# A change to a kernel

A Trainium2 kernel in raw Bass. Each change is traced through the code before it is run; then its result is given, and at the end why.

## The inputs

From the reference program:

~~~python
kernel_name = 'mk_xattn_ffn_d4_seqx_r8_65de11'
~~~

The reference program's inputs, by name, type and shape:

~~~text
x: float32 [2, 256, 512]
ctx_4096: float32 [2, 512, 512]
mask_1x1xSxS2_ff0: float32 [1, 1, 256, 512]
L0_xattn_x1_scale: float32 [1]
L0_xattn_x1_zp: float32 [1]
L0_xattn_x2_scale: float32 [1]
L0_xattn_x2_zp: float32 [1]
L0_ffn_qweight: int32 [8, 512, 16]
L0_ffn_lut4: float32 [512, 16]
L0_ffn_lut8: float32 [512, 256]
L0_ffn_bias: float32 [512]
L1_xattn_Wq_d: float32 [512, 64]
L1_xattn_W_qk: float32 [64, 512]
L1_xattn_Wkv_d: float32 [512, 32]
L1_xattn_Wv_u: float32 [32, 512]
L1_ffn_w_gate: float32 [1376, 512]
L1_ffn_w_up: float32 [1376, 512]
L1_ffn_w_down: float32 [512, 1376]
L1_ffn_s_gate: float32 [1]
L1_ffn_s_up: float32 [1]
L1_ffn_s_down: float32 [1]
L2_xattn_q_proj_w: float32 [4096, 512]
L2_xattn_k_proj_w: float32 [1024, 512]
L2_xattn_v_proj_w: float32 [1024, 512]
L2_xattn_o_proj_w: float32 [512, 4096]
L2_xattn_q_norm_w: float32 [128]
L2_xattn_k_norm_w: float32 [128]
L2_ffn_router_weight: float32 [64, 512]
L2_ffn_router_bias: float32 [64]
L2_ffn_expert_bias: float32 [64, 512]
L3_xattn_conv_w: float32 [1, 2, 7]
L3_xattn_bn_gamma: float32 [1]
L3_xattn_bn_beta: float32 [1]
L3_ffn_Wb: float32 [512, 512]
L3_ffn_bias: float32 [512]
L3_ffn_Wr: float32 [8, 512]
L3_ffn_A: float32 [8, 16, 512]
L3_ffn_Bm: float32 [8, 512, 16]
~~~

## The kernel

This version passes the check below. Parts that the changes do not touch are left out, as marked.

~~~python
from contextlib import ExitStack
import numpy as np
import concourse.bass as bass
from concourse import mybir
F32, BF16, I32, F32R = mybir.dt.float32, mybir.dt.bfloat16, mybir.dt.int32, mybir.dt.float32r
ALU = mybir.AluOpType
ACT = mybir.ActivationFunctionType
AX = mybir.AxisListType
P = 128
B, SEQ, D = 2, 256, 512
CTX = 512
TILES = B * SEQ // P
TPB = SEQ // P
KT = D // P
CTILES = B * CTX // P
# ... lines 16 to 18 left out
BANKS = 8
class Own:
    def __init__(self, engine, semaphore):
        self.engine, self.semaphore, self.count = engine, semaphore, 0
# ... lines 23 to 25 left out
    def wait(self):
        self.engine.wait_ge(self.semaphore, self.count)
class Core:
    def __init__(self, nc, stack):
        self.nc, self.stack, self.norms, self.turned, self.label = nc, stack, 0, 0, ""
        self.used, self.stale = [], []
        sb = self.sbuf
        self.x = sb("x", [P, TILES, D], F32)
        self.xn = sb("xn", [P, TILES, D], F32)
        self.xnT = sb("xnT", [P, KT, TILES * P], F32)
        self.ctxT = sb("ctxT", [P, KT, B * CTX], F32)
        self.ident = sb("ident", [P, P], F32)
# ... lines 38 to 45 left out
        self.bank = [stack.enter_context(nc.psum_tensor(f"bank{i}", [P, 512], F32)) for i in range(BANKS)]
        self.vown = Own(nc.vector, self.keep("vector_own"))
        self.pown = Own(nc.gpsimd, self.keep("gpsimd_own"))
        self.aown = Own(nc.scalar, self.keep("scalar_own"))
# ... lines 50 to 71 left out
    def keep(self, name):
        return self.stack.enter_context(self.nc.semaphore(name))
# ... lines 74 to 76 left out
def after(step, steps=1):
# ... lines 78 to 82 left out
        self.engine, self.semaphore, self.i, self.per, self.base, self.count = engine, semaphore, i, per, base, 0
# ... lines 84 to 86 left out
    def wait(self):
        value = self.base + self.count
        self.engine.wait_ge(self.semaphore, value if self.i is None else self.i * self.per + value)
class StepOwn:
    def __init__(self, engine, semaphore, step, per):
        self.engine, self.semaphore, self.step, self.per, self.count = engine, semaphore, step, per, 0
# ... lines 93 to 95 left out
    def wait(self):
        self.engine.wait_ge(self.semaphore, at(self.step, self.per, self.count))
# ... lines 98 to 109 left out
def norm_rows(k, n):
    v = k.nc.vector
    v.wait_ge(k.rstd_ready, n + 1)
    for t in range(TILES):
        v.tensor_scalar(k.xn[:, t, :], k.x[:, t, :], k.meanvar[:, t, 0:1], k.rstd[:, t:t + 1],
                        ALU.subtract, ALU.mult).then_inc(k.xn_ready, 1)
# ... lines 116 to 134 left out
def tile_norms_vector(k, n, ready=None):
    v, own = k.nc.vector, k.vown
# ... lines 137 to 149 left out
    def rows(t):
        v.wait_ge(k.tile_rstd, TILES * n + t + 1)
        v.tensor_scalar(k.xn[:, t, :], k.x[:, t, :], k.meanvar[:, t, 0:1], k.rstd[:, t:t + 1],
                        ALU.subtract, ALU.mult).then_inc(k.tile_xn, 1)
# ... lines 154 to 170 left out
    v, own = k.nc.vector, k.vown
# ... lines 172 to 176 left out
def tile_rows_vector(k, n, t):
    v = k.nc.vector
    v.wait_ge(k.tile_rstd, TILES * n + t + 1)
    v.tensor_scalar(k.xn[:, t, :], k.x[:, t, :], k.meanvar[:, t, 0:1], k.rstd[:, t:t + 1],
                    ALU.subtract, ALU.mult).then_inc(k.tile_xn, 1)
# ... lines 182 to 199 left out
        sb = lambda name, shape, dtype: k.sbuf("tw_" + name, shape, dtype, stack)
# ... lines 201 to 254 left out
def ternary_totals_tensor(k, bank):
    tw, pe = k.ternary, k.nc.tensor
    pe.wait_ge(tw.summed, len(tw.PIECES))
    pe.matmul(bank[:, 0:len(tw.PIECES)], k.ones[:, :], tw.total[:, :], start=True, stop=True).then_inc(tw.total_psum, 1)
# ... lines 259 to 263 left out
        last = k.vown(v.tensor_reduce(tw.sums[:, w:w + 1], bank[:, tw.FIRST_OF[w]:tw.FIRST_OF[w + 1]], AX.X, ALU.add))
# ... lines 265 to 311 left out
def layer0(k, dram):
# ... lines 313 to 321 left out
    with ExitStack() as s:
# ... lines 323 to 352 left out
        S_ = {x: k.sem(f"l0_{x}") for x in names}
        WT, C, X, Y, KEYS = k.bank[0:2], k.bank[2:4], k.bank[2:4], k.bank[4:8], (k.bank[1], k.bank[0])
        weight_bank = lambda o: (k.bank[0], k.bank[2], k.bank[3], k.bank[2])[o]
        with nc.Block(no_gpsimd_drain=True) as block:
# ... lines 357 to 370 left out
            def _(g):
# ... lines 372 to 374 left out
                g.memset(k.ident[:, :], 0.0).then_inc(S_["identity_zeroed"], 1)
# ... lines 376 to 411 left out
            def _(v):
# ... lines 413 to 451 left out
                v.tensor_tensor(diff[:, :, :], lut[:, :, 1::2], lut[:, :, 0::2], ALU.subtract).then_inc(S_["diff_ready"], 1)
# ... lines 453 to 466 left out
                for t in range(TILES):
                    v.wait_ge(S_["x_rectified"], t + 1)
                    v.tensor_scalar(k.xn[:, t, :], k.xn[:, t, :], 255.0, ROUND, ALU.min, ALU.add).then_inc(S_["x_rounded"], 1)
# ... lines 470 to 492 left out
                def update(t):
                    v.wait_ge(S_["ffn_psum"], t + 1)
                    v.tensor_tensor(k.x[:, t, :], Y[t][:, :], k.x[:, t, :], ALU.add).then_inc(S_["x_done"], 1)
                    v.wait_ge(S_["x_done"], t + 1)
# ... lines 497 to 500 left out
            def _(a):
# ... lines 502 to 558 left out
                a.copy(lw.wv[:, :], lw.raw_v[:, :]).then_inc(lw.wv_high, 1)
                for b in range(B):
                    a.wait_ge(lw.keys_psum, b + 1)
                    a.copy(lw.keysT[:, b, :], KEYS[b][:, :]).then_inc(lw.keys_high, 1)
# ... lines 563 to 568 left out
            def _(pe):
# ... lines 570 to 579 left out
                def columns(b):
# ... lines 581 to 659 left out
        self.high, self.low = k.keep("context_high"), k.keep("context_low")
def context_split(k):
    c, g = k.context, k.nc.gpsimd
    for f in range(KT):
        g.tensor_copy(c.parts[:, 0, f, :], k.ctxT[:, f, :]).then_inc(c.high, 1)
        g.wait_ge(c.high, f + 1)
        g.tensor_tensor(c.parts[:, 1, f, :], k.ctxT[:, f, :], c.parts[:, 0, f, :], ALU.subtract).then_inc(c.low, 1)
class LatentWeights:
    def __init__(self, k, stack):
        sb = lambda name, shape, dtype: k.sbuf("l1_" + name, shape, dtype, stack)
# ... lines 670 to 685 left out
def latent_weights_split(k):
# ... lines 687 to 690 left out
    g.tensor_tensor(lw.wqk[:, 1, :], lw.raw_qk[:, :], lw.wqk[:, 0, :], ALU.subtract).then_inc(lw.wqk_low, 1)
def layer1_attention(k, dram):
# ... lines 693 to 706 left out
    with ExitStack() as s:
# ... lines 708 to 718 left out
        k.flags = k.xn[:, 3, :].bitcast(BF16).rearrange("p (j c) -> p j c", j=2)
# ... lines 720 to 723 left out
        S_ = {x: k.sem(f"l1a_{x}") for x in names}
        S, T, O, Q, X = k.bank[0:3], k.bank[3:5], k.bank[5], k.bank[6], k.bank[7]
# ... lines 726 to 735 left out
        with nc.Block(no_gpsimd_drain=True) as block:
# ... lines 737 to 748 left out
            def _(pe):
# ... lines 750 to 775 left out
                def turn(u):
                    if u >= 2:
                        pe.wait_ge(S_["probsT_ready"], u - 1)
                    pe.wait_ge(S_["probs_ready"], u + 1)
                    for c in range(CPB):
                        last = pe.transpose(T[u % 2][:, c * P:(c + 1) * P], probs[:, u % 4, c * P:(c + 1) * P],
                                            k.ident[:, :])
                    last.then_inc(S_["probsT_psum"], 1)
# ... lines 784 to 946 left out
            def _(a):
# ... lines 948 to 958 left out
                def copy_turned(u):
# ... lines 960 to 964 left out
                    a.copy(probsT[:, u % 8, :, :], T[u % 2][:, :].rearrange("p (c q) -> p c q", c=CPB))\
                     .then_inc(S_["probsT_ready"], 1)
                def copy_mixed(t):
# ... lines 968 to 970 left out
                    a.copy(mixedT[:, :], O[:, :]).then_inc(S_["mixedT_ready"], 1)
# ... lines 972 to 993 left out
def layer1_ffn(k, dram):
# ... lines 995 to 997 left out
    I, IT, TAIL, wscale = INNER, IT1, TAIL1, tw.wscale
# ... lines 999 to 1001 left out
    with ExitStack() as s:
# ... lines 1003 to 1027 left out
        half = lambda h: slice(h * TPB, (h + 1) * TPB)
        G, U, T, O = k.bank[0:2], k.bank[2:4], k.bank[4:6], k.bank[6:8]
        with nc.Block(no_gpsimd_drain=True) as block:
# ... lines 1031 to 1048 left out
            def _(a):
                def x4T_copy(t):
                    a.wait_ge(x4T_psum, t + 1)
                    a.copy(x4T[:, :, t * P:(t + 1) * P],
                           T[t % 2][:, 0:256].bitcast(BF16).rearrange("p (f c) -> p f c", f=KT)).then_inc(x4T_ready, 1)
                for t in range(TILES):
                    a.wait_ge(k.tile_xn, TILES * n + t + 1)
                    a.activation(t1[:, t, :], k.xn[:, t, :], ACT.Abs, accum_out=beta[:, t:t + 1]).then_inc(beta_ready, 1)
                x4T_copy(0)
                x4T_copy(1)
                def x8T_copy(t):
                    for half, (first, last) in enumerate(((0, 8), (8, IT))):
                        a.wait_ge(x8T_psum, 2 * t + half + 1)
                        rows = P if half == 0 else TAIL
                        source = T[half][:, :].bitcast(BF16).rearrange("p (f c) -> p f c", f=8)
                        if half == 0:
                            a.copy(x8T[:, 0:8, t * P:(t + 1) * P], source).then_inc(x8T_ready, 1)
                        else:
                            k.aown(a.copy(x8T[:, 8:IT - 1, t * P:(t + 1) * P], source[:, 0:IT - 9, :]))
                            a.copy(x8T[0:TAIL, IT - 1, t * P:(t + 1) * P], source[0:TAIL, IT - 9, :])\
# ... lines 1069 to 1088 left out
            def _(v):
                own = k.vown
                tile_variance_vector(k, TILES - 1)
                def quantise4(h):
# ... lines 1093 to 1100 left out
                    for t in tiles:
                        own(v.tensor_scalar(t1[:, t, :], k.xn[:, t, :], SQRT7, binv[:, t:t + 1], ALU.mult, ALU.mult))
                    own.wait()
                    for t in tiles:
                        own(v.tensor_scalar(t1[:, t, :], t1[:, t, :], ROUND, ROUND, ALU.add, ALU.subtract))
# ... lines 1106 to 1137 left out
                def rounded(t):
                    own(v.tensor_scalar(inner[:, t % 2, :], inner[:, t % 2, :], ROUND, ROUND, ALU.add, ALU.subtract))
# ... lines 1140 to 1176 left out
            def _(pe):
                def turn4(t):
# ... lines 1179 to 1181 left out
                    for f in range(KT):
                        last = pe.transpose(T[t % 2][:, 0:256].bitcast(BF16)[:, f * P:(f + 1) * P],
# ... lines 1184 to 1187 left out
                def turn8(t):
                    pe.wait_ge(x8_ready, t + 1)
                    for f in range(IT):
# ... lines 1191 to 1194 left out
                        last = pe.transpose(T[half][:, :].bitcast(BF16)[0:rows, f % 8 * P:(f % 8 + 1) * P],
# ... lines 1196 to 1198 left out
                def gate_up(t):
                    pe.wait_ge(x4T_ready, t + 1)
                    for c, (c0, c1) in enumerate(CHUNKS):
# ... lines 1202 to 1207 left out
                        for w, bank, ready in ((GATE, G, gate_psum), (UP, U, up_psum)):
                            for f in range(KT):
                                last = pe.matmul(bank[i % 2][:, 0:c1 - c0], x4T[:, f, t * P:(t + 1) * P],
# ... lines 1211 to 1243 left out
        sb = lambda name, shape, dtype: k.sbuf("l2_" + name, shape, dtype, stack)
# ... lines 1245 to 1258 left out
def first_group_split(k):
# ... lines 1260 to 1263 left out
    for f in range(0, KT, 2):
        last = g.tensor_tensor(gw.wkv[:, 1, f:f + 2], gw.raw_kv[:, f:f + 2, :], gw.wkv[:, 0, f:f + 2], ALU.subtract)
# ... lines 1266 to 1269 left out
    for f in range(KT):
        last = g.tensor_tensor(gw.wq[:, 1, f], gw.raw_q[:, f, :], gw.wq[:, 0, f], ALU.subtract)
    last.then_inc(gw.q_low, 1)
def layer2_attention(k, dram):
    nc, n, gw = k.nc, k.tile_norms - 1, k.group_weights
    HEADS, GROUPS, HD, REP, GW = 32, GROUPS2, HD2, REP2, GW2
    STEPS = GROUPS * B
    UNITS = REP * TPB
    PAIRS = REP
    CHUNKS = 1 + TPB
    KV = CPB // 2
    COPIES = KV + TPB
# ... lines 1282 to 1294 stand in the diff
        wo = k.sbuf("wo2", [P, 2, REP, D], F32R, s)
        raw_o = gw.raw_q
        rows = k.xn
        k.flags = k.xn[:, 3, :].bitcast(BF16).rearrange("p (j c) -> p j c", j=2)
        masked = k.xnT[:, 0:2, :]
        spread = k.xnT[:, 2:4, :].rearrange("p f c -> p (f c)")
# ... lines 1301 to 1305 left out
        keysT = k.sbuf("keysT2", [P, 2, B * CTX], F32R, s)
        values = k.sbuf("values2", [P, 2, CTILES, HD], F32R, s)
        mask = k.sbuf("mask", [P, TPB, CTX], F32, s)
        weights = k.sbuf("norm_weights", [P, 2], F32, s)
        keyscale = weights
        probs = k.sbuf("probs2", [P, 3, CTX], F32, s)
# ... lines 1312 to 1320 left out
        S_ = {x: k.sem(f"l2a_{x}") for x in names}
        S, T, V, R, J = k.bank[0:2], k.bank[2:4], k.bank[4], k.bank[5], k.bank[6:8]
# ... lines 1323 to 1331 left out
        def turned(step, c):
            b, source = batch(step), R[:, :]
            if c == KEYS:
                return [keysT[:, part, b * CTX:(b + 1) * CTX] for part in range(2)], source
            return ([queriesT[:, part, :, c * P:(c + 1) * P] for part in range(2)],
                    source.rearrange("p (h q) -> p h q", h=REP))
        with nc.Block(no_gpsimd_drain=True) as block:
            @block.sync
            def _(sp):
# ... lines 1341 to 1368 left out
                with sp.Fori(0, STEPS // 2 - 1) as i:
                    run((i, 1))
                    run((i, 2))
                run((None, STEPS - 1), last=True)
# ... lines 1373 to 1376 left out
            def _(g):
                k.clear_stale()
                def kv_weights_low(step):
                    g.wait_ge(gw.kv_high, group(step) + 2)
                    g.tensor_tensor(wkv[:, 1], gw.raw_kv[:, :, :], wkv[:, 0], ALU.subtract).then_inc(gw.kv_low, 1)
                def q_weights_low(step):
                    g.wait_ge(gw.q_high, group(step) + 2)
                    g.tensor_tensor(wq[:, 1], gw.raw_q[:, :, :], wq[:, 0], ALU.subtract).then_inc(gw.q_low, 1)
                def o_weights_low(step, half):
                    heads = slice(half * REP // 2, (half + 1) * REP // 2)
                    if half == 0:
                        g.wait_ge(S_["o_high"], group(step) + 1)
                    g.tensor_tensor(wo[:, 1, heads], raw_o[:, heads], wo[:, 0, heads], ALU.subtract)\
# ... lines 1390 to 1400 left out
                def scale_heads(step, j):
                    heads = slice(2 * j, 2 * j + 2)
# ... lines 1403 to 1413 left out
                    g.tensor_tensor(headsT[:, 1, heads, :], mixed[:, heads, :], headsT[:, 0, heads, :], ALU.subtract)\
# ... lines 1415 to 1442 left out
                with g.Fori(0, STEPS // 2 - 1) as i:
                    run((i, 1))
                    run((i, 2))
                run((None, STEPS - 1), last=True)
                for j in range(2):
                    scale_heads((None, STEPS - 1), j)
            @block.tensor
            def _(pe):
# ... lines 1451 to 1472 left out
                def project_q(step, t, half):
# ... lines 1474 to 1478 left out
                    last = product((S if is_start(step) else J)[t][:, :],
                                   [[xnT2[:, a, f, token:token + P] for a in range(2)] for f in range(KT)],
# ... lines 1481 to 1497 left out
                def turn_rows(step, c):
# ... lines 1499 to 1502 left out
                    for h in range(REP):
                        last = pe.transpose(R[:, h * P:(h + 1) * P], rows[:, c, h * P:(h + 1) * P], k.ident[:, :])
                    last.then_inc(S_["rowsT_psum"], 1)
                def scores(step, u):
# ... lines 1507 to 1513 left out
                    product(S[u % 2][:, :], [[queriesT[:, a, h, token:token + P] for a in range(2)]],
                            [[keysT[:, x, b * CTX:(b + 1) * CTX] for x in range(2)]]).then_inc(S_["scores_psum"], 1)
                def turn_probs(step, u):
# ... lines 1517 to 1519 left out
                    for c in range(CPB):
                        last = pe.transpose(T[u % 2][:, c * P:(c + 1) * P], probs[:, u % 3, c * P:(c + 1) * P],
                                            k.ident[:, :])
# ... lines 1523 to 1576 left out
                start, final = (None, 0), (None, STEPS - 1)
                def turn_x(t):
# ... lines 1579 to 1581 left out
                    for f in range(KT):
                        last = pe.transpose(T[t % 2][:, f * P:(f + 1) * P], k.xn[:, t, f * P:(f + 1) * P], k.ident[:, :])
# ... lines 1584 to 1587 left out
                pe.wait_ge(k.context.low, KT)
# ... lines 1589 to 1606 left out
                with pe.Fori(0, STEPS // 2 - 1) as i:
# ... lines 1608 to 1615 left out
            def _(a):
# ... lines 1617 to 1619 left out
                def copy_kv(step, j):
                    a.wait_ge(S_["kv_psum"], at(step, KV, j + 1))
                    both = J[j][:, :].rearrange("p (r c) -> p r c", r=2)
                    a.copy(rows[:, KEYS, j * 2 * HD:(j + 1) * 2 * HD].rearrange("p (r c) -> p r c", r=2), both[:, :, 0:HD])
# ... lines 1624 to 1631 left out
                    a.copy(values[:, 0, r:r + 2, :], both[:, :, HD:2 * HD]).then_inc(S_["values_high"], 1)
                def copy_q(step, t):
                    source = (S if is_start(step) else J)[t]
                    a.wait_ge(S_["q_psum"], at(step, TPB, t + 1))
                    a.copy(rows[:, t, :], source[:, :])
# ... lines 1637 to 1640 left out
                def rowsT_high(step, c):
                    a.wait_ge(S_["rowsT_psum"], at(step, CHUNKS, TURNS.index(c) + 1))
                    (high, _), source = turned(step, c)
                    if c == KEYS:
                        a.activation(high, source, ACT.Copy, scale=keyscale[:, 0:1]).then_inc(S_["rowsT_high"], 1)
                    else:
                        a.copy(high, source).then_inc(S_["rowsT_high"], 1)
# ... lines 1648 to 1655 left out
                def probsT_high(step, u):
# ... lines 1657 to 1660 left out
                    a.copy(probsT[:, 0, p % 2, :, u % 2 * P:(u % 2 + 1) * P],
                           T[u % 2][:, :].rearrange("p (c q) -> p c q", c=CPB)).then_inc(S_["probsT_high"], 1)
                def copy_mixed(step, p):
                    a.wait_ge(S_["mix_psum"], at(step, PAIRS, p + 1))
                    a.wait_ge(S_["heads_low"], headed(after(step, -1), p // 2 + 1))
                    a.copy(mixed[:, p, :], V[:, 0:SEQ]).then_inc(S_["mix_copied"], 1)
                def kv_weights_high(group):
                    a.wait_ge(gw.kv_loaded, 16 * group + 16)
                    a.copy(wkv[:, 0], gw.raw_kv[:, :, :]).then_inc(gw.kv_high, 1)
                def q_weights_high(group, half):
                    if half == 0:
                        a.wait_ge(gw.q_loaded, 16 * group + 16)
                    tiles = slice(half * KT // 2, (half + 1) * KT // 2)
                    last = a.copy(wq[:, 0, tiles], gw.raw_q[:, tiles, :])
                    if half == 1:
                        last.then_inc(gw.q_high, 1)
                def o_weights_high(step):
                    a.wait_ge(S_["o_loaded"], 16 * group(step) + 16)
                    a.copy(wo[:, 0], raw_o[:, :, :]).then_inc(S_["o_high"], 1)
# ... lines 1680 to 1707 left out
                start, final = (None, 0), (None, STEPS - 1)
                for t in range(TILES):
                    a.wait_ge(S_["xnT_psum"], t + 1)
                    a.copy(xnT2[:, 0, :, t * P:(t + 1) * P], T[t % 2][:, :].rearrange("p (f c) -> p f c", f=KT))\
# ... lines 1712 to 1721 left out
                with a.Fori(0, STEPS // 2 - 1) as i:
# ... lines 1723 to 1727 left out
            def _(v):
                def values_low(step, j):
                    v.wait_ge(S_["values_high"], at(step, KV, j + 1))
                    r = batch(step) * CPB + 2 * j
                    v.tensor_tensor(values[:, 1, r:r + 2, :], J[j][:, :].rearrange("p (r c) -> p r c", r=2)[:, :, HD:2 * HD],
                                    values[:, 0, r:r + 2, :], ALU.subtract).then_inc(S_["values_low"], 1)
                def rowsT_low(step, c):
                    v.wait_ge(S_["rowsT_high"], at(step, CHUNKS, TURNS.index(c) + 1))
                    (high, low), source = turned(step, c)
                    if c == KEYS:
                        v.scalar_tensor_tensor(low, source, keyscale[:, 0:1], high, ALU.mult, ALU.subtract)\
                         .then_inc(S_["rowsT_low"], 1)
                    else:
                        v.tensor_tensor(low, source, high, ALU.subtract).then_inc(S_["rowsT_low"], 1)
# ... lines 1742 to 1752 left out
                def probsT_low(step, u):
                    p = u // 2
                    v.wait_ge(S_["probsT_high"], at(step, UNITS, u + 1))
                    columns = slice(u % 2 * P, (u % 2 + 1) * P)
                    v.tensor_tensor(probsT[:, 1, p % 2, :, columns], T[u % 2][:, :].rearrange("p (c q) -> p c q", c=CPB),
                                    probsT[:, 0, p % 2, :, columns], ALU.subtract).then_inc(S_["probsT_low"], 1)
# ... lines 1759 to 1762 left out
                def run(step, first=False, last=False):
                    following, before = after(step), after(step, -1)
                    own = LoopOwn(v, S_["bisection"], step[0], 2 * OWN_STEP, OWN_AT[step[1]])
                    pairs = CHOICE.get(step[1], ())
                    pieces = [(r, piece) for r in pairs for piece in range(CHOICE_PIECES)]
                    for u in range(UNITS):
# ... lines 1769 to 1791 left out
                        for r, piece in pieces[u * len(pieces) // UNITS:(u + 1) * len(pieces) // UNITS]:
                            choose_piece(k, own, r, piece)
                    if not first:
                        add_out(before, 1)
                start, final = (None, 0), (None, STEPS - 1)
                for t in range(TILES):
                    v.wait_ge(S_["xnT_high"], t + 1)
                    v.tensor_tensor(xnT2[:, 1, :, t * P:(t + 1) * P], T[t % 2][:, :].rearrange("p (f c) -> p f c", f=KT),
                                    xnT2[:, 0, :, t * P:(t + 1) * P], ALU.subtract).then_inc(S_["xnT_low"], 1)
# ... lines 1801 to 1818 left out
                with v.Fori(0, STEPS // 2 - 2) as i:
                    run((i, 1))
                    run((i, 2))
                run((None, STEPS - 3))
                run((None, STEPS - 2))
# ... lines 1824 to 1827 left out
                v.wait_ge(S_["out_added"], TPB * (STEPS + 1))
                v.wait_ge(S_["bisection"], OWN_END)
TOPK = 154
BISECT_PER_ROUND = 8 + 5
def bisection_buffers(k):
    k.flip = k.sbuf("flip", [P, CTILES], F32)
    k.counts = k.sbuf("counts", [P, CTILES], F32)
    k.found = k.sbuf("found", [P, CTILES], I32)
    k.candidate = k.sbuf("candidate", [P, CTILES], I32)
    k.bits = k.sbuf("bits", [P, 2, CTILES], I32)
    k.enough = k.sbuf("enough", [P, CTILES], F32)
    k.set_bit = k.sbuf("set_bit", [P, CTILES], I32)
    k.above = k.sbuf("above", [P, CTILES], F32)
    k.left = k.sbuf("left", [P, CTILES], F32)
def row_tile(ctxT, r):
    return ctxT[:, r // B, r % B * CTX:(r % B + 1) * CTX]
def bisection_start_count(k, own, j):
    own.wait()
    for r in (2 * j, 2 * j + 1):
        own(k.nc.vector.tensor_scalar(k.flags[:, r % 2], row_tile(k.ctxT, r), 0.0, 0.0, ALU.is_ge, ALU.add,
# ... lines 1848 to 1865 left out
def bisection_count(k, own, j):
    own.wait()
    for r in (2 * j, 2 * j + 1):
        own(k.nc.vector.tensor_scalar(k.flags[:, r % 2], row_tile(k.ctxT, r), k.candidate[:, r:r + 1].bitcast(F32), 0.0,
# ... lines 1870 to 1876 left out
CHOICE_PIECES = 5
CHOICE_COUNT = 2 + 3 + 2 + 2 + 2
def choose_piece(k, own, r, piece):
    v, two, limit = k.nc.vector, (0, 1), k.found[:, :].bitcast(F32)
    row = [row_tile(k.ctxT, r + j) for j in two]
    own.wait()
    if piece == 0:
        for j in two:
            own(v.tensor_scalar(k.flags[:, j], row[j], limit[:, r + j:r + j + 1], 0.0, ALU.is_gt, ALU.add,
                                accum_out=k.above[:, r + j:r + j + 1]))
    if piece == 1:
        for j in two:
            own(v.tensor_scalar(row[j][:, SEQ:2 * SEQ], row[j][:, 0:SEQ], limit[:, r + j:r + j + 1], None, ALU.is_equal))
        own(v.tensor_scalar(k.left[:, r:r + 2], k.above[:, r:r + 2], -1.0, float(TOPK), ALU.mult, ALU.add))
    if piece == 2:
        for j in two:
            own(v.tensor_tensor_scan(row[j][:, 0:SEQ], row[j][:, SEQ:2 * SEQ], row[j][:, SEQ:2 * SEQ], 0.0, ALU.add, ALU.max))
    if piece == 3:
        for j in two:
            own(v.scalar_tensor_tensor(row[j][:, SEQ:2 * SEQ], row[j][:, 0:SEQ], k.left[:, r + j:r + j + 1],
                                       row[j][:, SEQ:2 * SEQ], ALU.is_le, ALU.mult))
    if piece == 4:
        for j in two:
            own(v.tensor_tensor(row[j][:, 0:SEQ], k.flags[:, j, 0:SEQ], row[j][:, SEQ:2 * SEQ], ALU.add))
def chosen(k, b):
    return k.ctxT[:, :, b * CTX:b * CTX + SEQ]
# ... lines 1903 to 1916 left out
def tail(k, dram):
# ... lines 1918 to 1922 left out
    LOW = LORAS * RANK
    SCALING = 2.0
# ... lines 1925 to 1931 stand in the diff
        logits = sb("logits", [P, TILES, EXPERTS])
        expd = sb("expd", [P, TILES, EXPERTS])
# ... lines 1934 to 1950 left out
        raw_wb = sb("raw_wb", [P, KT, D])
        wb = sb("wb", [P, 2, KT, D], F32R)
        wra = sb("wra", [P, KT, LORAS + LOW])
        bm = sb("bm", [LOW, D])
        bias = sb("bias3", [P, D])
        xnT2 = sb("xnT_parts", [P, 2, KT, TILES * P], F32R)
# ... lines 1957 to 1964 left out
        low = sb("low", [P, TILES, LOW])
        lowT = sb("lowT", [LOW, TILES * P])
        names = ("router_loaded", "band_loaded", "wb_loaded", "lora_loaded", "turned_psum", "turned",
# ... lines 1968 to 1978 stand in the diff
                sp.dma_start(router[:, :, :], dram["routerT"].rearrange("(f p) e -> p f e", p=P)).then_inc(S_["router_loaded"], 16)
                sp.dma_start(rbias[:, :], dram["L2_ffn_router_bias"].unsqueeze(0).broadcast_to([P, EXPERTS]))\
# ... lines 1981 to 1986 left out
                sp.dma_start(raw_wb[:, :, :], dram["wbT"].rearrange("(f p) c -> p f c", p=P)).then_inc(S_["wb_loaded"], 16)
                sp.dma_start(wra[:, :, :], dram["wraT"].rearrange("(f p) c -> p f c", p=P)).then_inc(S_["lora_loaded"], 16)
                sp.dma_start(bias[:, :], dram["L3_ffn_bias"].unsqueeze(0).broadcast_to([P, D])).then_inc(S_["lora_loaded"], 16)
                sp.dma_start(bm[:, :], dram["bmT"]).then_inc(S_["lora_loaded"], 16)
                for t in range(TILES):
                    sp.wait_ge(S_["x_done"], t + 1)
# ... lines 1993 to 1996 left out
            def _(g):
                k.clear_stale()
                tile_norms_gpsimd(k, n0)
                g.memset(lower[:, :, :], 1.0).then_inc(S_["lower_zeroed"], 1)
                g.wait_ge(S_["lower_zeroed"], 1)
# ... lines 2002 to 2011 stand in the diff
            @block.tensor
            def _(pe):
                def keep_busy(bank, count):
                    for _ in range(count):
                        pe.matmul(k.bank[bank][:, :], k.ident16[:, :],
# ... lines 2017 to 2028 stand in the diff
                        pe.wait_ge(S_["router_loaded"], 48)
                    pe.wait_ge(S_["turned"], t + 1)
                    for f in range(KT):
                        last = pe.matmul(k.bank[2][:, t * EXPERTS:(t + 1) * EXPERTS], k.xnT[:, f, t * P:(t + 1) * P],
# ... lines 2033 to 2035 left out
                keep_busy(7, 16)
                for t in range(TILES):
# ... lines 2038 to 2044 stand in the diff
                last.then_inc(S_["denseT_psum"], 1)
                pe.wait_ge(S_["denseT_ready"], 1)
                for t in range(TILES):
                    pe.matmul(k.bank[4 + t][:, :], denseT[:, t * P:(t + 1) * P], ebias[:, :],
                              start=True, stop=True).then_inc(S_["mix_psum"], 1)
                keep_busy(3, 10)
# ... lines 2051 to 2057 stand in the diff
                    first, end = max(0, 1 - blk), min(KT, KT + 1 - blk)
                    last = pe.matmul(k.bank[2][:, first * 4:end * 4], band[:, c, blk, :],
                                     features[:, c, first + blk - 1:end + blk - 1].rearrange("p f r b -> p (f r b)"),
                                     start=j == 0, stop=j == 5)
                last.then_inc(S_["z_psum"], 1)
                for source, ready, bank, done in ((z, "z_ready", 3, "sum_psum"), (sq, "sq_ready", 0, "sumsq_psum")):
                    pe.wait_ge(S_[ready], 1)
                    pe.matmul(k.bank[bank][:, 0:16], k.ones[:, :], source[:, :, :, :].rearrange("p f r b -> p (f r b)"),
                              start=True, stop=True).then_inc(S_[done], 1)
                keep_busy(7, 20)
                for t in range(TILES):
                    pe.wait_ge(S_["gated_ready"], KT * (t // TPB + 1))
                    for f in range(KT):
                        last = pe.transpose(k.bank[4 + t][:, f * P:(f + 1) * P],
                                            gated[:, 1, f, t // TPB, t % TPB * P:(t % TPB + 1) * P], k.ident[:, :])
                    last.then_inc(S_["back_psum"], 1)
                def low_rank(t):
                    for f in range(KT):
                        last = pe.matmul(k.bank[2 + t // 2][:, t % 2 * 256:t % 2 * 256 + LORAS + LOW],
# ... lines 2077 to 2115 stand in the diff
                                    rbias[:, :].unsqueeze(1).broadcast_to([P, TILES, EXPERTS]), ALU.add))
                own.wait()
                own(v.tensor_reduce(top[:, :], logits[:, :, :], AX.X, ALU.max))
                own.wait()
                v.tensor_tensor(logits[:, :, :], logits[:, :, :], over_experts(top), ALU.subtract).then_inc(S_["shifted"], 1)
# ... lines 2121 to 2127 left out
                v.tensor_tensor(dense[:, :, :], expd[:, :, :], rest[:, :, :], ALU.subtract).then_inc(S_["dense_ready"], 1)
# ... lines 2129 to 2135 left out
                for t in range(TILES):
                    own(v.scalar_tensor_tensor(k.x[:, t, :], k.xn[:, t, :], wsum[:, t:t + 1], k.x[:, t, :],
                                               ALU.mult, ALU.add))
                own.wait()
                def mixed(t):
                    v.wait_ge(S_["mix_psum"], t + 1)
                    v.scalar_tensor_tensor(k.x[:, t, :], k.bank[4 + t][:, :], total[:, t:t + 1], k.x[:, t, :],
# ... lines 2143 to 2146 left out
                for b in range(B):
                    xnT = k.xnT[:, :, b * SEQ:(b + 1) * SEQ]
                    v.wait_ge(S_["turned"], TILES + TPB * (b + 1))
                    v.tensor_tensor(parts[:, 0, :, b], chosen(k, b), xnT, ALU.mult).then_inc(S_["parts_ready"], 1)
                    v.wait_ge(S_["parts_ready"], 2 * b + 1)
                    v.tensor_tensor(parts[:, 1, :, b], xnT, parts[:, 0, :, b], ALU.subtract).then_inc(S_["parts_ready"], 1)
# ... lines 2153 to 2155 left out
                v.wait_ge(S_["sums_ready"], BRANCHES * B)
                for branch, count in ((0, TOPK), (1, SEQ - TOPK)):
                    own(v.tensor_scalar(features[:, 1, :, branch, :], features[:, 1, :, branch, :], 1.0 / SEQ, SEQ / count,
# ... lines 2159 to 2164 stand in the diff
                v.wait_ge(S_["z_ready"], 1)
                v.wait_ge(S_["sum_psum"], 1)
                own(v.tensor_reduce(moment[:, :], k.bank[3][:, 0:16].rearrange("p (f r b) -> p r f b", f=KT, r=BRANCHES),
                                    AX.XY, ALU.add))
                own.wait()
                own(v.tensor_scalar(moment[:, :], moment[:, :], 1.0 / (B * D), None, ALU.mult))
                own.wait()
# ... lines 2172 to 2182 stand in the diff
                v.wait_ge(S_["band_loaded"], 48)
                own(v.tensor_scalar(z[:, :, :, :], z[:, :, :, :], gamma[:, 0:1], beta[:, 0:1], ALU.mult, ALU.add))
                own.wait()
# ... lines 2186 to 2196 left out
                def gated_back(t):
                    v.wait_ge(S_["back_psum"], t + 1)
                    v.tensor_tensor(k.x[:, t, :], k.bank[4 + t][:, :], k.x[:, t, :], ALU.add).then_inc(S_["x_gated"], 1)
                    v.wait_ge(S_["x_gated"], t + 1)
# ... lines 2201 to 2208 stand in the diff
                    own(v.tensor_tensor(k.x[:, t, :], k.x[:, t, :], bias[:, :], ALU.add))
                v.wait_ge(S_["low_psum"], TILES)
                for h in range(2):
                    own(v.tensor_copy(gates[:, 2 * h:2 * h + 2, :],
                                      k.bank[2 + h][:, :].rearrange("p (t c) -> p t c", t=2)[:, :, 0:LORAS]))
# ... lines 2214 to 2217 left out
                v.tensor_tensor(gates[:, :, :], gates[:, :, :], over_loras(top), ALU.subtract).then_inc(S_["gates_shifted"], 1)
# ... lines 2219 to 2230 left out
                v.wait_ge(S_["lower_ready"], 1)
# ... lines 2232 to 2246 left out
                for t in range(TILES):
                    h = k.bank[2 + t // 2][:, t % 2 * 256 + LORAS:t % 2 * 256 + LORAS + LOW]
                    v.tensor_tensor(low[:, t, :].rearrange("p (e r) -> p e r", r=RANK), h.rearrange("p (e r) -> p e r", r=RANK),
                                    weight[:, t, :].unsqueeze(2).broadcast_to([P, LORAS, RANK]), ALU.mult)\
# ... lines 2251 to 2266 stand in the diff
                a.activation(expd[:, :, :], logits[:, :, :], ACT.Exp).then_inc(S_["expd_ready"], 1)
                a.wait_ge(S_["denseT_psum"], 1)
                a.copy(denseT[:, :], k.bank[3][0:EXPERTS, :]).then_inc(S_["denseT_ready"], 1)
# ... lines 2270 to 2275 stand in the diff
                        for f in range(KT):
                            last = a.activation(gated[:, branch, f, b, :], parts[:, branch, f, b, :], ACT.Copy,
                                                accum_out=features[:, 1, f, branch, b:b + 1])
                        last.then_inc(S_["sums_ready"], 1)
                a.wait_ge(S_["relu_ready"], 1)
                a.activation(sq[:, :, :, :], z[:, :, :, :], ACT.Exp, scale=-1.0).then_inc(S_["exp_ready"], 1)
                a.wait_ge(S_["z_ready"], 2)
                for j in range(KT * B):
# ... lines 2284 to 2295 stand in the diff
    inverse = nc.dram_tensor("inverse_sums", (P, 8), F32, kind="Internal").ap()
    with ExitStack() as stack:
        k = Core(nc, stack)
# ... lines 2299 to 2315 left out
def layout(inputs):
# ... lines 2317 to 2319 left out
    a["ctxT"] = np.ascontiguousarray(ctx.reshape(B * CTX, D).T)
# ... lines 2321 to 2331 left out
    for name, source in (("w_gateT", "L1_ffn_w_gate"), ("w_upT", "L1_ffn_w_up"), ("w_downT", "L1_ffn_w_down"),
                         ("routerT", "L2_ffn_router_weight"), ("wbT", "L3_ffn_Wb")):
        a[name] = np.ascontiguousarray(a.pop(source).T)
    G, H = 8, 128
    wkv = np.stack([a.pop("L2_xattn_k_proj_w").reshape(G, H, D), a.pop("L2_xattn_v_proj_w").reshape(G, H, D)], axis=1)
    wkv = wkv.reshape(G, 2 * H, D)
    a["wkvT"] = np.ascontiguousarray(np.concatenate([wkv, wkv[:1]]).reshape(-1, D).T)
    wq = a.pop("L2_xattn_q_proj_w").reshape(G, -1, D)
    a["wqT"] = np.ascontiguousarray(np.concatenate([wq, wq[:1]]).reshape(-1, D).T)
    wo = a.pop("L2_xattn_o_proj_w").T
# ... lines 2342 to 2351 left out
    low = a.pop("L3_ffn_A")
    a["wraT"] = np.ascontiguousarray(np.concatenate([a.pop("L3_ffn_Wr").T, low.reshape(-1, D).T], axis=1))
# ... lines 2354 to 2368 left out
~~~

## The check

Each version is built for the chip and then run in the instruction-level simulator with its race detector on. The run must end, and the outputs must be finite and agree with the reference within bounds. A version can fail by a data race, a semaphore race, a deadlock, NaN or inf, wrong values, a read of memory that it has not written, or a refusal by the build. The simulator fills memory that was never written with NaN and refuses most reads of bytes that still belong to an earlier tile.

## Change 1, to the kernel above

~~~diff
--- before.py
+++ after.py
@@ -1282,13 +1282,13 @@
     SCALE = HD ** -0.5
     KEYS = TPB
     TURNS = (KEYS, 0, 1)
-    CHOICE = {STEPS - 2: (0, 2), STEPS - 1: (4,)}
+    CHOICE = {STEPS - 2: (0, 2), STEPS - 1: (4, 6)}
     OWN_STEP = 2 * BISECT_PER_ROUND
     OWN_COUNTED = (STEPS - 1) * OWN_STEP
     OWN_AT = {x: OWN_STEP * (x + 1) for x in (0, 1, 2, STEPS - 3)}
     OWN_AT[STEPS - 2] = OWN_COUNTED
     OWN_AT[STEPS - 1] = OWN_COUNTED + 2 * CHOICE_COUNT
-    OWN_END = OWN_COUNTED + 3 * CHOICE_COUNT
+    OWN_END = OWN_COUNTED + 4 * CHOICE_COUNT
     with ExitStack() as s:
         ctxT2, wq, wkv = gw.ctxT2, gw.wq, gw.wkv
         xnT2 = k.sbuf("xnT2", [P, 2, KT, TILES * P], F32R, s)
@@ -1925,7 +1925,6 @@
     out = k.out
     with ExitStack() as s:
         sb = lambda name, shape, dtype=F32: k.sbuf(name, shape, dtype, s)
-        k.flags = sb("flags", [P, 2, CTX], BF16)
         router = sb("router", [P, KT, EXPERTS])
         rbias = sb("rbias", [P, EXPERTS])
         ebias = sb("ebias", [EXPERTS, D])
@@ -1968,11 +1967,13 @@
                  "logits_psum", "shifted", "expd_ready", "dense_ready", "denseT_psum", "denseT_ready", "mix_psum", "x_mixed",
                  "parts_ready", "sums_ready", "features_ready", "z_psum", "z_ready", "sum_psum", "sq_ready",
                  "sumsq_psum", "var_ready", "rstd_ready", "relu_ready", "exp_ready", "crucial_gated", "gated_ready",
-                 "back_psum", "x_gated", "wb_high", "wb_low", "lower_zeroed", "lower_ready", "parts_low", "low_psum", "gates_shifted",
+                 "back_psum", "x_gated", "wb_high", "wb_low", "lower_zeroed", "lower_ready", "parts_high", "parts_low", "low_psum", "gates_shifted",
                  "gexp_ready", "low_ready", "lowT_psum", "lowT_ready", "out_psum", "x_done", "stored")
         S_ = {x: k.sem(f"tail_{x}") for x in names}
         T = k.bank[0:2]
-        turned_from = lambda t: T[t % 2][:, :].rearrange("p (f c) -> p f c", f=KT)
+        turn_bank = lambda n, t: k.bank[(0, 1, 6, 7)[t]] if n == 2 else T[t % 2]
+        last_bank = lambda t: k.bank[(4, 5, 0, 1)[t]]
+        turned_from = lambda n, t: turn_bank(n, t)[:, :].rearrange("p (f c) -> p f c", f=KT)
         with nc.Block(no_gpsimd_drain=True) as block:
             @block.sync
             def _(sp):
@@ -2002,10 +2003,6 @@
                 g.affine_select(out=lower[:, :, :], in_=lower[:, :, :], compare_op=ALU.is_gt, fill=0.0, base=0,
                                 pattern=[[1, LORAS], [-1, LORAS]], channel_multiplier=0).then_inc(S_["lower_ready"], 1)
                 tile_norms_gpsimd(k, n0 + 1)
-                g.wait_ge(S_["wb_loaded"], 16)
-                g.tensor_copy(wb[:, 0], raw_wb[:, :, :]).then_inc(S_["wb_high"], 1)
-                g.wait_ge(S_["wb_high"], 1)
-                g.tensor_tensor(wb[:, 1], raw_wb[:, :, :], wb[:, 0], ALU.subtract).then_inc(S_["wb_low"], 1)
                 g.wait_ge(S_["var_ready"], 1)
                 g.tensor_tensor(rstd3[:, :], moment[:, :], k.minus_half[:, 0:BRANCHES], ALU.pow).then_inc(S_["rstd_ready"], 1)
                 tile_norms_gpsimd(k, n0 + 2)
@@ -2017,12 +2014,10 @@
                                   k.ident16[:, :].unsqueeze(1).broadcast_to([P, KT, P]), start=True, stop=True)
                 def turn(n, t):
                     pe.wait_ge(k.tile_xn, TILES * (n0 + n) + t + 1)
-                    if t >= 2:
+                    if t >= 2 and n < 2:
                         pe.wait_ge(S_["turned"], TILES * n + t - 1)
-                        if n == 2:
-                            pe.wait_ge(S_["parts_low"], t - 1)
                     for f in range(KT):
-                        last = pe.transpose(T[t % 2][:, f * P:(f + 1) * P], k.xn[:, t, f * P:(f + 1) * P], k.ident[:, :])
+                        last = pe.transpose(turn_bank(n, t)[:, f * P:(f + 1) * P], k.xn[:, t, f * P:(f + 1) * P], k.ident[:, :])
                     last.then_inc(S_["turned_psum"], 1)
                 def expert_logits(t):
                     if t == 0:
@@ -2038,7 +2033,7 @@
                     turn(0, t)
                 for t in range(TILES):
                     expert_logits(t)
-                keep_busy(7, 28)
+                keep_busy(7, 18)
                 pe.wait_ge(S_["dense_ready"], 1)
                 for t in range(TILES):
                     last = pe.transpose(k.bank[3][0:EXPERTS, t * P:(t + 1) * P], dense[:, t, :], k.ident[:, :])
@@ -2051,7 +2046,7 @@
                 for t in range(TILES):
                     turn(1, t)
                 pe.wait_ge(S_["x_mixed"], TILES)
-                keep_busy(7, 64)
+                keep_busy(7, 46)
                 pe.wait_ge(S_["band_loaded"], 48)
                 pe.wait_ge(S_["features_ready"], 1)
                 for j, (blk, c) in enumerate((blk, c) for blk in (1, 0, 2) for c in range(2)):
@@ -2077,39 +2072,40 @@
                                          k.xnT[:, f, t * P:(t + 1) * P], wra[:, f, :], start=f == 0, stop=f == KT - 1)
                     last.then_inc(S_["low_psum"], 1)
                 def dense_product(t):
+                    pe.wait_ge(S_["parts_low"], t + 1)
                     for f in range(KT):
                         for i, (a, b) in enumerate(PARTS):
-                            pe.matmul(k.bank[4 + t][:, :], xnT2[:, a, f, t * P:(t + 1) * P], wb[:, b, f, :],
+                            pe.matmul(last_bank(t)[:, :], xnT2[:, a, f, t * P:(t + 1) * P], wb[:, b, f, :],
                                       start=f == 0 and i == 0, stop=False, skip_group_check=True)
                 keep_busy(3, 10)
-                turn(2, 0)
-                turn(2, 1)
+                pe.wait_ge(S_["x_gated"], TILES)
+                for t in range(TILES):
+                    turn(2, t)
+                pe.wait_ge(S_["wb_low"], KT)
+                dense_product(0)
                 pe.wait_ge(S_["lora_loaded"], 48)
                 for t in range(TILES):
-                    if t + 2 < TILES:
-                        turn(2, t + 2)
                     pe.wait_ge(S_["turned"], 2 * TILES + t + 1)
                     low_rank(t)
-                pe.wait_ge(S_["wb_low"], 1)
-                pe.wait_ge(S_["parts_low"], TILES)
-                pe.wait_ge(S_["x_gated"], TILES)
-                for t in range(TILES):
-                    dense_product(t)
+                dense_product(1)
+                dense_product(2)
                 for t in range(TILES):
                     pe.wait_ge(S_["low_ready"], t + 1)
-                    last = pe.transpose(k.bank[0][:, t * P:(t + 1) * P], low[:, t, :], k.ident[:, :])
+                    last = pe.transpose(k.bank[6][:, t * P:(t + 1) * P], low[:, t, :], k.ident[:, :])
                 last.then_inc(S_["lowT_psum"], 1)
+                dense_product(3)
                 pe.wait_ge(S_["lowT_ready"], 1)
                 for t in range(TILES):
-                    pe.matmul(k.bank[4 + t][:, :], lowT[:, t * P:(t + 1) * P], bm[:, :],
+                    pe.matmul(last_bank(t)[:, :], lowT[:, t * P:(t + 1) * P], bm[:, :],
                               start=False, stop=True, skip_group_check=True).then_inc(S_["out_psum"], 1)
             @block.vector
             def _(v):
                 own = k.vown
+                def wb_low(f):
+                    v.wait_ge(S_["wb_high"], f + 1)
+                    v.tensor_tensor(wb[:, 1, f, :], raw_wb[:, f, :], wb[:, 0, f, :], ALU.subtract).then_inc(S_["wb_low"], 1)
                 over_experts = lambda a: a[:, :].unsqueeze(2).broadcast_to([P, TILES, EXPERTS])
                 tile_norms_vector(k, n0)
-                for piece in range(CHOICE_PIECES):
-                    choose_piece(k, own, CTILES - 2, piece)
                 v.wait_ge(S_["router_loaded"], 48)
                 v.wait_ge(S_["logits_psum"], 1)
                 own(v.tensor_tensor(logits[:, :, :], k.bank[2][:, 0:TILES * EXPERTS].rearrange("p (t e) -> p t e", e=EXPERTS),
@@ -2159,6 +2155,8 @@
                                         ALU.mult, ALU.mult))
                 own.wait()
                 v.engine_nop().then_inc(S_["features_ready"], 1)
+                wb_low(0)
+                wb_low(1)
                 v.wait_ge(S_["z_psum"], 1)
                 spread = lambda a: a.unsqueeze(1).unsqueeze(3).broadcast_to([P, KT, BRANCHES, B])
                 v.tensor_copy(z[:, :, :, :].rearrange("p f r b -> p (f r b)"), k.bank[2][:, 0:16]).then_inc(S_["z_ready"], 1)
@@ -2172,11 +2170,13 @@
                 own(v.tensor_tensor(z[:, :, :, :], z[:, :, :, :], spread(moment[:, :]), ALU.subtract))
                 own.wait()
                 v.tensor_tensor(sq[:, :, :, :], z[:, :, :, :], z[:, :, :, :], ALU.mult).then_inc(S_["sq_ready"], 1)
+                wb_low(2)
                 v.wait_ge(S_["sumsq_psum"], 1)
                 own(v.tensor_reduce(moment[:, :], k.bank[0][:, 0:16].rearrange("p (f r b) -> p r f b", f=KT, r=BRANCHES),
                                     AX.XY, ALU.add))
                 own.wait()
                 v.tensor_scalar(moment[:, :], moment[:, :], 1.0 / (B * D), EPS, ALU.mult, ALU.add).then_inc(S_["var_ready"], 1)
+                wb_low(3)
                 v.wait_ge(S_["rstd_ready"], 1)
                 own(v.tensor_tensor(z[:, :, :, :], z[:, :, :, :], spread(rstd3[:, :]), ALU.mult))
                 own.wait()
@@ -2201,8 +2201,8 @@
                 tile_norms_vector(k, n0 + 2, gated_back)
                 v.wait_ge(S_["lora_loaded"], 48)
                 for t in range(TILES):
-                    v.wait_ge(S_["turned"], 2 * TILES + t + 1)
-                    v.tensor_tensor(xnT2[:, 1, :, t * P:(t + 1) * P], turned_from(t), xnT2[:, 0, :, t * P:(t + 1) * P],
+                    v.wait_ge(S_["parts_high"], t + 1)
+                    v.tensor_tensor(xnT2[:, 1, :, t * P:(t + 1) * P], turned_from(2, t), xnT2[:, 0, :, t * P:(t + 1) * P],
                                     ALU.subtract).then_inc(S_["parts_low"], 1)
                 v.wait_ge(k.tile_xn, TILES * (n0 + 3))
                 for t in range(TILES):
@@ -2251,16 +2251,15 @@
                      .then_inc(S_["low_ready"], 1)
                 for t in range(TILES):
                     v.wait_ge(S_["out_psum"], t + 1)
-                    v.tensor_tensor(k.x[:, t, :], k.bank[4 + t][:, :], k.x[:, t, :], ALU.add).then_inc(S_["x_done"], 1)
+                    v.tensor_tensor(k.x[:, t, :], last_bank(t)[:, :], k.x[:, t, :], ALU.add).then_inc(S_["x_done"], 1)
             @block.scalar
             def _(a):
                 def turned(n, t):
                     a.wait_ge(S_["turned_psum"], TILES * n + t + 1)
-                    columns = slice(t * P, (t + 1) * P)
-                    if n == 2:
-                        k.aown(a.copy(xnT2[:, 0, :, columns], turned_from(t)))
-                        k.aown.wait()
-                    a.copy(k.xnT[:, :, columns], turned_from(t)).then_inc(S_["turned"], 1)
+                    a.copy(k.xnT[:, :, t * P:(t + 1) * P], turned_from(n, t)).then_inc(S_["turned"], 1)
+                def part_high(t):
+                    a.wait_ge(S_["turned_psum"], TILES * 2 + t + 1)
+                    a.copy(xnT2[:, 0, :, t * P:(t + 1) * P], turned_from(2, t)).then_inc(S_["parts_high"], 1)
                 for t in range(TILES):
                     turned(0, t)
                 a.wait_ge(S_["shifted"], 1)
@@ -2270,6 +2269,9 @@
                 a.wait_ge(S_["logits_psum"], 1)
                 for t in range(TILES):
                     turned(1, t)
+                a.wait_ge(S_["wb_loaded"], 16)
+                for f in range(KT):
+                    a.copy(wb[:, 0, f, :], raw_wb[:, f, :]).then_inc(S_["wb_high"], 1)
                 for b in range(B):
                     for branch in range(BRANCHES):
                         a.wait_ge(S_["parts_ready"], 2 * b + branch + 1)
@@ -2284,12 +2286,15 @@
                     f, b = j % KT, j // KT
                     a.activation(gated[:, 0, f, b, :], parts[:, 0, f, b, :], ACT.Copy, scale=z[:, f, 0, b:b + 1])\
                      .then_inc(S_["crucial_gated"], 1)
-                for t in range(TILES):
+                part_high(0)
+                for t in range(TILES):
+                    if t + 1 < TILES:
+                        part_high(t + 1)
                     turned(2, t)
                 a.wait_ge(S_["gates_shifted"], 1)
                 a.activation(gexp[:, :, :], gates[:, :, :], ACT.Exp).then_inc(S_["gexp_ready"], 1)
                 a.wait_ge(S_["lowT_psum"], 1)
-                a.copy(lowT[:, :], k.bank[0][:, :]).then_inc(S_["lowT_ready"], 1)
+                a.copy(lowT[:, :], k.bank[6][:, :]).then_inc(S_["lowT_ready"], 1)
 def build(nc, dram, out):
     ternary = [nc.dram_tensor(f"ternary{w}", (INNER, D) if w == DOWN else (D, INNER), BF16, kind="Internal").ap()
                for w in range(3)]
~~~

### Trace

1. The hunks, in order.
- `CHOICE` gains pair 6 in the last step; `OWN_END` becomes `OWN_COUNTED + 4 * CHOICE_COUNT`. Touches `bisection`, `k.flags`, `ctxT` rows 6 and 7.
- The tail's own `k.flags` buffer is removed.
- New semaphore `parts_high`; `turn_bank(2, t)` is banks 0, 1, 6, 7; `last_bank(t)` is banks 4, 5, 0, 1.
- GpSimd no longer splits `wb`; its waits on `wb_loaded` and `wb_high` go.
- `turn(2, t)` loses the waits on `turned` and `parts_low`.
- `keep_busy` counts change: 28 to 18, 64 to 46.
- TensorE end: wait on `x_gated`, four turns, `wb_low >= KT`, `dense_product(0)`, the low ranks, products 1 and 2, `low` transposes into bank 6, product 3, final matmuls into `last_bank`.
- VectorE: `wb_low(f)` added four times, `choose_piece` removed, the `xnT2` low part waits on `parts_high` in place of `turned`, the final add reads `last_bank`.
- ScalarE: `part_high(t)` split from `turned`, four `wb` copies, `lowT` read from bank 6.

2. Choice counts. `CTILES` is 8, so the removed tail call used r = 6, the pair now in `CHOICE`. `CHOICE_COUNT` is 2+3+2+2+2 = 11. The last step starts at `OWN_COUNTED + 22` and runs two pairs, 22 increments, ending at `OWN_COUNTED + 44`, which equals the new `OWN_END`. `pieces` has 10 entries over `UNITS` = 8, and the slices `u*10//8` cover 0 to 10. Each piece opens with `own.wait()`, so pair 6's write of `k.flags` follows pair 4's last read. Step `STEPS - 2` has this shape already, with `OWN_AT[STEPS - 1]` counting its 22. `k.flags` here is `k.xn[:, 3, :]`, while `rows` uses slots 0, 1 and `KEYS` = 2. The counts agree. No printed tail line reads `k.flags` after the removal.

3. The `wb` split. ScalarE waits `wb_loaded >= 16`, then copies f = 0..3, taking `wb_high` to 4. `wb_low(f)` waits `wb_high >= f + 1`, then reads `raw_wb[:, f]` and `wb[:, 0, f]`. TensorE waits `wb_low >= 4` before `dense_product(0)`. The copies stand before the `sums_ready` activations, and `wb_low(0)` stands after `features_ready`, so no cycle forms. All operands are in SBUF. ScalarE copies and VectorE subtracts into F32R appear in printed lines for `wo` and `values`. This chain is ordered from load to matmul.

4. Can the four `turn(2, t)` overwrite a bank still being read? Bank 0 last held the `sumsq_psum` sums, read by VectorE before `var_ready`, which lies upstream of `gated_ready` and `x_gated`. Bank 1 was read by `turned(1, 3)`, upstream of `parts_ready`. Banks 6 and 7 held the back transposes for t = 2, 3, read in `gated_back`. The line `pe.wait_ge(S_["x_gated"], TILES)` now stands before all four turns and closes both. It also covers bank 4 and bank 5 for products 0 and 1. `x_gated` needs only `back_psum`, issued earlier on TensorE.

5. Readers of `turn_bank(2, t)`. `turned_psum` reaches 9, 10, 11, 12 for t = 0..3. The ScalarE order is now:
`part_high(0)`, `part_high(1)`, `turned(2,0)`, `part_high(2)`, `turned(2,1)`, `part_high(3)`, `turned(2,2)`, `turned(2,3)`.
The banks read are 0, 1, 0, 6, 1, 7, 6, 7.
VectorE runs, for t = 0: `v.wait_ge(S_["parts_high"], 1)`, then the subtract with `turned_from(2, 0)`, bank 0, on all 128 partitions.

6. Is VectorE's read of bank 0 ordered against ScalarE's second read of bank 0? Before the change VectorE waited `turned >= 2 * TILES + t + 1`, which came after both ScalarE copies. That wait is gone from the loop. `parts_high = 1` fires after the first ScalarE copy only. `turned(2, 0)` waits only on `turned_psum >= 9`, and no ScalarE line waits on `parts_low`. So the subtract on bank 0 and `a.copy(k.xnT[...], turned_from(2, 0))` have no edge in either direction.
For t = 1: VectorE starts after `part_high(1)`, while `turned(2,1)` on bank 1 is three copies later, again unordered. For t = 3: VectorE starts after `part_high(3)`, and ScalarE reads bank 6, then bank 7, with no wait. The staggering separates the reads in time only. The Trainium skill, "PSUM — Partial Sum Buffer", states that two engines on one bank and quadrant at once raise a collision, a ScalarE read against a VectorE read included, and that such readers get wrong data. Printed pairs of this kind elsewhere are ordered, for example: `values_low` waits `values_high`, `rowsT_low` waits `rowsT_high`, `probsT_low` waits `probsT_high`, each after ScalarE's last read of that bank. Here four pairs on banks 0, 1, 6, 7 are unordered: a PSUM bank conflict.

7. Later writes to the turn banks. `dense_product(2)` writes bank 0 after `parts_low >= 3` and after `turned >= 12` from the `low_rank` loop, so both readers of bank 0 are done. `dense_product(3)` writes bank 1 after `parts_low >= 4`. The `low` transposes write bank 6 after `turned >= 12`, and `low_ready` comes later on VectorE than the subtracts; `parts_low >= 3` was already waited in product 2. These close.

8. Accumulation. Each product has `start=f == 0 and i == 0` in its own bank: 4, 5, 0, 1. Between them, `low_rank` starts groups in banks 2 and 3 and the transposes go to bank 6, so no open group loses its written-bits. The final matmuls add with `start=False` after `lowT_ready`, and VectorE reads after `out_psum >= t + 1`. ScalarE reads bank 6 after `lowT_psum`, while product 3 writes bank 1.

9. Deadlock. `dense_product(0)` needs `parts_low >= 1`, which needs `parts_high` and `lora_loaded`, none behind TensorE's later work. `low_ready` needs `low_psum >= 4`, issued before the wait. The body of `tile_norms_vector` is partly left out. No printed cycle exists.

10. Weighing. Counts, banks and accumulation close. The one fault is step 6: the waits on `turned` were the only order between ScalarE's second read and VectorE's read of the same tile in the turn banks, and the missing edge is absent on every schedule. Both accesses are reads, which leaves some room for a pass where the reads do not overlap in time. The forecast is a bank conflict, first at bank 0 between the subtract for t = 0 and `turned(2, 0)`.

Verdict before the run: it fails with a data race (chance of passing: 30 in 100).

### Result

The version failed with a data race.

~~~text
PsumBankConflict: PSUM bank conflict (core 0): DVE READ(bank0) and the earlier Activation READ(bank0) both use PSUM bank 0, partitions 0-31, and nothing orders them: the earlier instruction is Activation instruction #984 and engine DVE is only synchronized with Activation instructions through #982.
Prior Instruction I-6744 : ACT TensorCopy wait:S[tail_turned_psum]>=9 out=[dt.float32@xnT_set:[[2048, 128], [512, 4], [1, 128]]] in=[dt.float32@bank0_set:[[512, 128], [1, 512]]]  update:S[tail_turned]++1
Current Instruction I-6624 : DVE TensorTensor wait:S[tail_parts_high]>=1 out=[dt.float32r@tail_xnT_parts_set+2048:[[4096, 128], [512, 4], [1, 128]]] in=[dt.float32@bank0_set:[[512, 128], [1, 512]], dt.float32r@tail_xnT_parts_set:[[4096, 128], [512, 4], [1, 128]]] op=AluOpType.subtract  update:S[tail_parts_low]++1
~~~

## Trying a fix

Step 6 found this: on bank0, DVE I-6624, released by `tail_parts_high>=1`, is synchronized with Activation through #982, while `turned(2, 0)` is #984 (I-6744). This repair orders every subtract after `turned(2, t)` too; one added wait in the VectorE loop covers all four pairs.

~~~diff
--- before.py
+++ after.py
@@ -2203,4 +2203,5 @@
                 for t in range(TILES):
                     v.wait_ge(S_["parts_high"], t + 1)
+                    v.wait_ge(S_["turned"], 2 * TILES + t + 1)
                     v.tensor_tensor(xnT2[:, 1, :, t * P:(t + 1) * P], turned_from(2, t), xnT2[:, 0, :, t * P:(t + 1) * P],
                                     ALU.subtract).then_inc(S_["parts_low"], 1)
~~~

`turned` reaches 9 to 12 after ScalarE's second reads of banks 0, 1, 6 and 7, so each subtract follows both reads; `parts_high` still covers the `xnT2` write. ScalarE waits only on `turned_psum`, and TensorE issues all four turns before it waits on `parts_low`, so the new wait closes no cycle. Counts and space are unchanged. The remaining risk is a later fault hidden behind this stop, above all in the reused banks. Chance of passing: 88 in 100.

The patched version passed the check.

The patched version passed, though it was not run on a chip. The added wait cures the fault: each subtract now follows both ScalarE reads of its bank, and the split into `part_high` and `turned` stays. For t below 3 the wait also puts the subtract for t behind `part_high(t + 1)`, which reads another bank and stands before `turned(2, t)`. Calling `turned(2, t)` before `part_high(t + 1)` would drop that extra order; no run tested this.

## Why change 1 failed

The Trainium skill, "PSUM — Partial Sum Buffer", gives the deciding rule: two engines may not use one bank and quadrant at once, reads against reads included. Before the change, `v.wait_ge(S_["turned"], 2 * TILES + t + 1)` put the subtract behind both ScalarE copies.

A chip is exposed too: where the two reads overlap, that page reports a collision error and mostly wrong data. No chip run shows whether they overlap.

The trace in hindsight. Step 6 decided it. The result settles the doubt in step 10: the missing order between two reads is enough to fail. In the patched version, the `t + 1` in the restored wait on `turned` also orders the pairs on banks 1, 6 and 7.

Step 3 is wrong on one precedent: the printed subtract into `wo` is `g.tensor_tensor`, on GpSimd. Of the two buffers it names, only `values` shows a VectorE subtract into F32R. The result does not turn on this.

Steps 2, 4 and 9 rested partly on left-out lines: the values of `REP` and `UNITS`, the increments of `gated_ready`, and the body of `tile_norms_vector`.

To carry over. When a change splits or moves the semaphore that releases a reader of a PSUM bank, list every access by another engine to the same quadrants of that bank, reads included, and check that waits still order each pair in one direction, directly or through other instructions; staggering the issue order does not order them.
